# A change to a kernel

A Trainium2 kernel in raw Bass. Each change is traced through the code before it is run; then its result is given, and at the end why.

## The inputs

From the reference program:

~~~python
kernel_name = 'mk_macaron_d1_jaxref_r8_3e8491'
~~~

The reference program's inputs, by name, type and shape:

~~~text
L0_attn_x: float32 [8, 256, 256]
L0_attn_wq_idx: float32 [256, 2048]
L0_attn_wk_idx: float32 [256, 128]
L0_attn_w_iw: float32 [256, 16]
L0_attn_wq: float32 [256, 2048]
L0_attn_wk: float32 [256, 128]
L0_attn_wv: float32 [256, 128]
L0_attn_wo: float32 [2048, 256]
L0_ffn_gate_w: float32 [256, 8]
L0_ffn_w_gate: float32 [8, 256, 176]
L0_ffn_w_up: float32 [8, 256, 176]
L0_ffn_w_down: float32 [8, 176, 256]
L0_ffn_sw_gate: float32 [256, 352]
L0_ffn_sw_up: float32 [256, 352]
L0_ffn_sw_down: float32 [352, 256]
~~~

## The kernel

This version passes the check below. Parts that the changes do not touch are left out, as marked.

~~~python
import numpy as np
import concourse.bass as bass
import concourse.mybir as mybir
from collections import Counter
# ... lines 5 to 10 stand in the diff
NE = 8
HE = 176
NT = 39
BLOCK = 2432
PLACES = ([4608 + BLOCK * e for e in range(8)], [0, 2432, 4864, 8192, 10624, 13056, 16384, 18816])
ROOM = 2176
SPARE = NE * ROOM
BATCHES = (((0, 1), (2, 3)), ((0, 1), (2,), (3,)))
NEG = -1e30
MARK = -3e38
SCALE = float(128) ** -0.5
# ... lines 22 to 28 stand in the diff
        return [("split", q, eh, el) for q in names]
    def norm(key, g, at, eng):
# ... lines 31 to 45 stand in the diff
            if s < len(tasks):
# ... lines 47 to 55 left out
    def sparse(n, fills):
        yield ("turn_x", n, 0)
        yield ("turn_x", n, 1)
        for j in range(NT + 2):
            if j + 4 < NT:
                yield ("fetch", n, j + 4)
            if j < NT:
                yield ("hidden", n, j)
            if 0 <= j - 1 < NT:
                yield ("turn_g", n, j - 1)
            if j >= 2:
                yield ("sink", n, j - 2)
            if j + 2 < NT:
                yield ("turn_x", n, j + 2)
            yield from fills(j)
    def prefetch(n):
        return [("fetch", n, j) for j in range(4)]
# ... lines 73 to 98 stand in the diff
            yield from split("act", "dve", parts[15])
        if (s, late) == (9, 1):
# ... lines 101 to 108 stand in the diff
            if i and i <= len(names):
                yield from split("pool", "pool", names[i - 1])
            if i < len(names):
                yield from bring(names[i])
    yield from sparse(0, fill2)
# ... lines 114 to 140 stand in the diff
            yield ("rough", "a", 4, 8, 4)
# ... lines 142 to 158 left out
    left = []
    def begin_topk(g):
        left.extend((what, g, b, r) for b in range(2) for what, r in [("best", r) for r in range(4)] + [("mask", 0)])
# ... lines 162 to 191 left out
    def prepare(U):
        at = lambda g: [(p, "m1", 4 * g, 4, 4 * g) for p in ("stats", "rough", "moments")]
        if U in (33, 34, 35):
# ... lines 195 to 199 left out
        elif U in (44, 45, 46):
# ... lines 201 to 207 left out
        elif U == 49:
            yield ("logits", 1, 1, 0)
# ... lines 210 to 220 stand in the diff
                yield ("centre", "m1", 2, 8, "act")
            elif U == 60:
                yield ("flip", "m1", 2, 1, 2)
# ... lines 224 to 232 stand in the diff
        idx = gi < NG
        if 0 < u < 14 and idx:
# ... lines 235 to 285 left out
        if U in (34, 36, 38):
# ... lines 287 to 296 left out
    def fill4(s, late):
# ... lines 298 to 302 left out
        if (s, late) == (0, 0):
            yield from norm("m1", 3, 12, "dve")
# ... lines 305 to 328 stand in the diff
    return {"m0": (0, 1, 2, 3), "a": (0, 1, 1, 1), "q": (0, 0, 0, 1), "m1": (4, 5, 0, 1)}[key][g]
# ... lines 330 to 335 left out
    kind = st[0]
# ... lines 337 to 347 left out
    if kind in ("turn_x", "hidden", "turn_g", "sink"):
        return ({"turn_x": 0, "hidden": 2, "turn_g": 4, "sink": 6}[kind] + st[2] % 2,)
    if kind in ("project", "q"):
# ... lines 351 to 353 left out
    if kind in ("l", "scores"):
# ... lines 355 to 357 left out
    if kind in ("values", "flip_p"):
# ... lines 359 to 362 left out
def tally(stages):
    n, at, whole = Counter(), {}, {}
    left = {}
    for st in stages:
        at[st] = dict(n)
        kind = st[0]
        n[kind] += 1
        for b in banks(st):
            n["bank", b] += 1
        if kind == "split":
            n["hi", st[2]] += 1
            n["lo", st[3]] += 1
        if kind == "flip":
            n["flipped", buffer(st[1], st[2])] = 2 * n["flip"]
# ... lines 377 to 395 stand in the diff
    def wait_ge(self, sem, value):
        if value > self.had.get(sem.name, 0):
            self.e.wait_ge(sem, value)
            self.had[sem.name] = value
def macaron_kernel(nc, x, cst_in, row_in, gw_in, wsh_in, wex_in, wqi_in, ws_in, wiw_in, wq_in, wo_in, out):
# ... lines 401 to 404 left out
    u32 = mybir.dt.uint32
    ALU = mybir.AluOpType
# ... lines 407 to 413 stand in the diff
            return stack.enter_context(nc.sbuf_tensor(name, shape, dt))
        def dram(name, shape, dt=f32):
            return nc.dram_tensor(name, shape, dt, kind="Internal").ap()
        def carve(arena, o, shape):
            v = arena[:, o:o + int(np.prod(shape))]
            if len(shape) == 2:
                v = v.rearrange("p (a b) -> p a b", b=shape[1])
            elif len(shape) == 3:
                v = v.rearrange("p (a b c) -> p a b c", b=shape[1], c=shape[2])
            return v
        def f(ap):
# ... lines 425 to 436 stand in the diff
        onesb = sb("onesb", [128, 128], bf16)
        upperb = sb("upperb", [128, 128], bf16)
# ... lines 439 to 445 stand in the diff
        W2 = sb("W2", [128, 2, 16])
        gws = sb("gws", [128, 2, 2 * NE], f32r)
        wiws = sb("wiws", [128, 2, 2 * NH], f32r)
        PA = sb("PA", [128, 2816])
        st6 = sb("st", [128, 16, 6])
# ... lines 451 to 461 stand in the diff
                            ("ST2", (NE,)), ("OC", (2,)), ("MM", (NE, NE)), ("gw", (2, NE)), ("wiw", (2, NH)),
                            ("upper", (128,)), ("ROW", (120,))):
# ... lines 464 to 466 left out
        (LG, O1, O2, EX, MS, T1, T2, m1, m2, k1, m1x, ts8, NTI, NTF, BE, IB, DE, ST2, OC, MM, gw, wiw, upper,
# ... lines 468 to 487 stand in the diff
            W = [PA[:, 2048:2816], A("W", [128, 768])]
# ... lines 489 to 491 left out
            QIH = R1[:, 18944:19200].rearrange("p (b n) -> p b n", b=2)
            QIL = R1[:, 19200:19456].rearrange("p (b n) -> p b n", b=2)
            QH = R1[:, 19456:20480].rearrange("p (r b n) -> p r b n", r=4, b=2)
            QL = R1[:, 20480:21504].rearrange("p (r b n) -> p r b n", r=4, b=2)
            QF = A("QF", [128, 4, 2, 128])
            KF = A("KF", [128, 2, 128])
            KH, KL = A("KH", [128, GT], f32r), A("KL", [128, GT], f32r)
            VH, VL = A("VH", [128, 4, 128], f32r), A("VL", [128, 4, 128], f32r)
            M8 = A("M8", [128, 4, 8])
            NB, SM, RC = (A(q, [128, 2, 4]) for q in ("NB", "SM", "RC"))
            KIH, KIL = A("KIH", [128, GT], f32r), A("KIL", [128, GT], f32r)
            R = A("R", [128, 2, 384])
            IW = A("IW", [128, 4, NH])
# ... lines 505 to 527 stand in the diff
            what, k = name[0], name[-1]
# ... lines 529 to 541 left out
            src, arena = {"wq": (wq_in, R1), "wo": (wo_in, R1[:, 8192:16384])}[what]
# ... lines 543 to 545 left out
        for st in stages:
# ... lines 547 to 551 left out
                held[k] = st[1]
# ... lines 553 to 566 stand in the diff
            return S[f"full{landed[name][0]}"], 16 * landed[name][1]
# ... lines 568 to 570 left out
        LAST = [[st for st in stages if st[0] == "count" and st[1] == m][-1] for m in range(2)]
# ... lines 572 to 577 stand in the diff
            if c < 0:
                return S["bank2"], 0
            return drained(GU[c], 2 + c % 2)
        def x_split(key, g):
            return [drained(FLIP[key, g], b) for b in FLIP[key, g][3:5]]
# ... lines 583 to 850 left out
        def _(e):
# ... lines 852 to 854 left out
            for st in stages:
# ... lines 856 to 867 left out
                elif kind == "centre" and a[3] == "act":
# ... lines 869 to 873 left out
                    elif key == "q":
                        t.wait_ge(S["lo_pool"], n[("lo", "pool")])
                    elif (key, g) == ("m1", 1):
                        t.wait_ge(S["bias"], 16)
                        t.wait_ge(S["acc"], 256)
# ... lines 879 to 885 stand in the diff
                    name = a[0]
                    _, w, dst = weight(name)
                    t.wait_ge(*arrived(name))
                    if name[0] in ("wqi", "sm"):
                        t.wait_ge(S["sink"], NT)
# ... lines 891 to 900 stand in the diff
                    t.wait_ge(S["gu"], 2 * c + 1)
                    t.wait_ge(*tm_done(c - 2))
                    t.wait_ge(S["sink"], n.get("sink", 0))
                    e.activation(MOE[m].SM[:, s % 2, :], PS[s % 2][:, :], ACT.Silu).then_inc(S[f"bank{s % 2}"], 1)
# ... lines 905 to 1014 left out
        def _(e):
            t = Lane(e)
            own = [0]
            wrote = {}
            def then(ins):
                own[0] += 1
                ins.then_inc(S["dve"], 1)
                return own[0]
            def after(value):
                t.wait_ge(S["dve"], value)
            def tt(o, p, q, alu):
                return e.tensor_tensor(o, p, q, alu)
            def ts(o, i, p, q, o1, o2=ALU.bypass):
                return e.tensor_scalar(o, i, p, q, o1, o2) if q is not None else e.tensor_scalar(o, i, p, None, o1)
            for st in stages:
                kind, a, n = st[0], st[1:], at[st]
# ... lines 1031 to 1042 stand in the diff
                    t.wait_ge(S["ghi"], 2)
                    tt(wiws[:, :, NH:2 * NH], wiw, f(wiws[:, :, 0:NH]), ALU.subtract).then_inc(S["gates"], 1)
                elif kind == "stats":
                    key, first_, num, o = a
# ... lines 1047 to 1056 left out
                elif kind in ("rough", "moments"):
                    key, first_, num, o = a
# ... lines 1059 to 1077 left out
                        e.scalar_tensor_tensor(vn, mv[:, q, 0], -1.0, vy, ALU.mult, ALU.mult).then_inc(S["rstd"], 1)
                elif kind == "centre" and a[3] == "dve":
                    key, g, o, _ = a
                    t.wait_ge(S["rstd"], n["moments"])
                    t.wait_ge(S["xt"], n.get(("flipped", buffer(key, g)), 0))
                    if key == "a":
                        t.wait_ge(S["sct1"], 128)
# ... lines 1085 to 1091 stand in the diff
                    name = a[0]
                    _, w, dst = weight(name)
                    t.wait_ge(S["hi_" + a[1]], n.get(("hi", a[1]), 0) + 1)
                    tt(dst[:, w:2 * w], room(name, w), f(dst[:, 0:w]),
                       ALU.subtract).then_inc(S["lo_dve"], 1)
                elif kind == "flip":
                    key, g = a[0:2]
                    H, L = SLOTS[slot(key, g)]
                    for dc, bank in enumerate(a[2:4]):
                        t.wait_ge(S["xh"], 2 * n.get("flip", 0) + 1 + dc)
                        tt(L[:, dc, :], PS[bank][:, :], f(H[:, dc, :]), ALU.subtract).then_inc(S[f"bank{bank}"], 1)
                elif kind == "logits":
                    m, g, bank = a
                    t.wait_ge(S["gate"], n.get("logits", 0) + 1)
# ... lines 1106 to 1112 stand in the diff
                    after(c)
                    tt(LG[:, 4 * g:4 * g + 4, :], LG[:, 4 * g:4 * g + 4, :], two[:, :, 1, :], ALU.add).then_inc(
                        S[f"bank{bank}"], 1)
                elif kind in ("pick", "sel"):
                    m, q = a
                    groups = BATCHES[m][q]
                    o, num = 4 * groups[0], 4 * len(groups)
                    r = slice(o, o + num)
                    across = lambda v: v[:, r].rearrange("p (t o) -> p t o", o=1).to_broadcast([128, num, NE])
# ... lines 1122 to 1182 left out
                    e.tensor_copy(XI[:, 1, r], k1[:, r]).then_inc(S["xi"], 1)
# ... lines 1184 to 1209 left out
                elif kind == "offs":
                    m, bank = a
                    t.wait_ge(S["offp"], m + 1)
                    if m:
                        t.wait_ge(S["hid"], NT)
# ... lines 1215 to 1259 stand in the diff
                    bank = 2 + s % 2
# ... lines 1261 to 1272 left out
                elif kind == "down" and a[2] == 2:
                    m, g, i = a
                    t.wait_ge(S["down"], n.get("down", 0) + 1)
                    for b in range(2):
                        xs = X[:, 4 * g + 2 * b:4 * g + 2 * b + 2, :]
                        y = PS[4 + b][:, :].rearrange("p (t d) -> p t d", d=D)
                        t.wait_ge(S["xres"], max(wrote.get(4 * g + 2 * b, 0), wrote.get(4 * g + 2 * b + 1, 0)))
                        e.scalar_tensor_tensor(xs, y, 0.5, xs, ALU.mult, ALU.add).then_inc(S["xres"], 1)
# ... lines 1281 to 1287 left out
                elif kind == "hidden":
# ... lines 1289 to 1291 left out
                    t.wait_ge(S["sil"], c + 1)
# ... lines 1293 to 1300 stand in the diff
                    t.wait_ge(S["gth"], NT * m + j + 1)
                    tt(MOE[m].GTL[0:88, j % 2, :], PS[bank][0:88, 0:256], f(MOE[m].GTH[0:88, j % 2, :]),
                       ALU.subtract).then_inc(S[f"bank{bank}"], 1)
                elif kind == "sink" and a[1] % 2 == 1:
                    m, j = a
# ... lines 1306 to 1321 stand in the diff
                    for k in range(4):
                        t.wait_ge(S[f"yst{k}"], 16 * len(range(k, NT, 4)))
                elif kind == "second":
                    t.wait_ge(S["y"], 64)
                elif kind == "project":
                    which, g = a
                    c = n.get("project", 0)
                    XH, XL = ((KIH, KIL), (KH, KL))[which]
                    t.wait_ge(S["kh"], c + 1)
                    tt(XL[:, :], PS[0][:, :], f(XH[:, :]), ALU.subtract).then_inc(S["bank0"], 1)
                elif kind == "values":
                    c = n.get("values", 0)
                    for z in range(2):
                        src = PS[3 + z][:, :].rearrange("p (t l n) -> p t l n", t=2, l=2)
# ... lines 1336 to 1437 left out
                elif kind == "wo" and a[0] % 16 >= 14:
# ... lines 1439 to 1441 left out
                    xs = X[:, 4 * g + 2 * b:4 * g + 2 * b + 2, :]
# ... lines 1443 to 1446 left out
        def _(e):
            t = Lane(e)
            own = [0]
            def then(ins):
# ... lines 1451 to 1459 stand in the diff
                    m = a[0]
                    if m == 0:
# ... lines 1462 to 1474 stand in the diff
                    name, eh, el = a
                    _, w, dst = weight(name)
                    if eh == "pool":
# ... lines 1478 to 1486 left out
                        e.tensor_copy(dst[:, 0:w], room(name, w)).then_inc(S["hi_pool"], 1)
                    if el == "pool":
# ... lines 1489 to 1514 stand in the diff
                    t.wait_ge(S["y"], 64)
# ... lines 1516 to 1535 left out
        def _(e):
# ... lines 1537 to 1546 left out
            for st in stages:
# ... lines 1548 to 1555 left out
                elif kind == "bring":
                    src, w, _ = weight(a[0])
# ... lines 1558 to 1563 left out
                elif kind == "zfill":
                    m = a[0]
                    t.wait_ge(S["blank"], m + 1)
                    c = LAST[m]
# ... lines 1568 to 1575 stand in the diff
                        t.wait_ge(S[f"sct{g}"], 128 * (m + 1))
                    t.wait_ge(S["zf"], 144 * (m + 1))
# ... lines 1578 to 1596 stand in the diff
            for g in range(NG):
                t.wait_ge(S[f"out{g}"], 16)
def kernel(**inputs):
# ... lines 1600 to 1609 left out
    down = _np.concatenate([a["ffn_sw_down"], _np.zeros((32, D), a["ffn_sw_down"].dtype)], axis=0).reshape(3, 128, D)
# ... lines 1611 to 1619 left out
    row = _np.concatenate([less.reshape(64), ROOM * _np.arange(NE), NE - _np.arange(NE), _np.diff(PLACES[0]), [0],
                           _np.diff(PLACES[1]), [0], _np.zeros(24)])
# ... lines 1622 to 1627 stand in the diff
        "row_in": row.astype(_np.float32),
# ... lines 1629 to 1647 left out
~~~

## The check

Each version is built for the chip and then run in the instruction-level simulator with its race detector on. The run must end, and the outputs must be finite and agree with the reference within bounds. A version can fail by a data race, a semaphore race, a deadlock, NaN or inf, wrong values, a read of memory that it has not written, or a refusal by the build. The simulator fills memory that was never written with NaN and refuses most reads of bytes that still belong to an earlier tile.

## Change 1, to the kernel above

~~~diff
--- before.py
+++ after.py
@@ -5,6 +5,7 @@
 from contextlib import ExitStack
 T = 2048
 D = 256
+DW = D + 2
 NG = 4
 GT = 512
 NH = 16
@@ -22,7 +23,6 @@
 EPS = 1e-5
 TILES = [(b, h, 384 * b + 128 * h, 128 * (h + 1)) for b in range(2) for h in range(2)]
 def order():
-    pend = []
     def bring(*names):
         return [("bring", q) for q in names]
     def split(eh, el, *names):
@@ -31,15 +31,9 @@
         return [(p, key, 4 * g, 4, at) for p in ("stats", "rough", "moments")] + [("centre", key, g, at, eng)]
     def part(n, q):
         return ("ex", n, q // 2, q % 2)
-    def collect(n, *tiles):
-        pend.extend(tiles)
-        return [("collect", n, i) for i in tiles]
-    def add(n, k):
-        out = [("add", n, i) for i in pend[:k]]
-        del pend[:k]
-        return out
     def scatters(n, *groups):
-        return [("scatter", n, i) for g in groups for i in range(4 * g, 4 * g + 4)]
+        return [st for r in range(2) for g in groups for st in
+                [("tag", n, g, r)] + [("scatter", n, i, r) for i in range(4 * g, 4 * g + 4)]]
     def shared(n, groups, fills):
         tasks = [(g, i) for g in groups for i in range(3)]
         for s in range(len(tasks) + 2):
@@ -73,26 +67,26 @@
     parts = [part(0, q) for q in range(16)]
     yield from [("load", "x0"), ("load", "ident"), ("load", "gw"), ("load", "x1"), ("load", "iw")]
     yield from bring(("sh", 0, 0)) + [("load", "x2"), ("load", "upper"), ("load", "row0"), ("load", "x3")]
-    yield from bring(("sh", 0, 1), ("sh", 0, 2), *parts)
+    yield from bring(("sh", 0, 1), ("sh", 0, 2), *parts[:7])
     yield from [("stats", "m0", 0, 4, 0), ("stats", "m0", 4, 4, 4), ("rough", "m0", 0, 8, 0), ("moments", "m0", 0, 8, 0)]
     yield from split("act", "dve", ("sh", 0, 0)) + [("gates",), ("blank", 0)]
     yield from [("centre", "m0", 0, 0, "act"), ("centre", "m0", 1, 4, "act"), ("stats", "m0", 8, 4, 8)]
-    yield from [("flip", "m0", 0, 6, 7), ("flip", "m0", 1, 4, 5), ("stats", "m0", 12, 4, 12), ("rough", "m0", 8, 8, 8)]
+    yield from [("flip", "m0", 0, 6, 7), ("flip", "m0", 1, 4, 5)] + split("act", "dve", ("sh", 0, 1))
+    yield from [("stats", "m0", 12, 4, 12), ("rough", "m0", 8, 8, 8)]
     yield from [("moments", "m0", 8, 8, 8), ("centre", "m0", 2, 8, "act"), ("centre", "m0", 3, 12, "act")]
-    yield from [("logits", 0, 0, 6), ("logits", 0, 1, 7), ("pick", 0, 0), ("sel", 0, 0)]
+    yield from [("logits", 0, 0, 6), ("logits", 0, 1, 7), ("pick", 0, 0), ("sel", 0, 0), ("shift", 0, 0)]
+    yield from split("act", "dve", ("sh", 0, 2))
     def fill1(s, late):
         if (s, late) == (0, 0):
-            yield from [("count", 0, 0, 3), ("place", 0, 0, 3)] + scatters(0, 0, 1)
-            yield from [("flip", "m0", 2, 4, 5), ("flip", "m0", 3, 6, 7)] + split("act", "dve", ("sh", 0, 1))
+            yield from [("count", 0, 0, 3), ("place", 0, 0, 3), ("choose", 0, 0)] + scatters(0, 0, 1)
+            yield from [("flip", "m0", 2, 4, 5), ("flip", "m0", 3, 6, 7)]
         elif (s, late) == (1, 0):
-            yield from [("logits", 0, 2, 4), ("logits", 0, 3, 5), ("pick", 0, 1), ("sel", 0, 1)]
-            yield from split("act", "dve", ("sh", 0, 2), parts[0])
+            yield from [("logits", 0, 2, 4), ("logits", 0, 3, 5), ("pick", 0, 1), ("sel", 0, 1), ("shift", 0, 1)]
+            yield from split("act", "dve", parts[0])
         elif (s, late) == (2, 0):
-            yield from [("count", 0, 1, 6), ("place", 0, 1, 6)] + scatters(0, 2, 3) + [("tables", 0)]
+            yield from [("count", 0, 1, 6), ("place", 0, 1, 6), ("choose", 0, 1)] + scatters(0, 2, 3) + [("tables", 0)]
         elif (s, late) == (3, 0):
-            yield from [("offs", 0, 7), ("zfill", 0)]
-        elif (s, late) == (6, 0):
-            yield ("slots", 0)
+            yield from [("offs", 0, 7), ("zfill", 0)] + bring(*parts[7:])
         if 2 <= s < 9 and not late:
             yield from split("act", "dve", *parts[2 * s - 3:2 * s - 1])
         if (s, late) == (8, 1):
@@ -101,8 +95,6 @@
             yield from prefetch(0)
     yield from shared(0, [0, 2, 3], fill1)
     def fill2(j):
-        if j == 3:
-            yield ("choose", 0)
         names = [("sm", 0), ("sm", 1)] + [("wqi", k) for k in range(2, 8)]
         if j >= 6 and j % 4 == 2:
             i = (j - 6) // 4
@@ -114,27 +106,25 @@
     def fill3(s, late):
         if not late:
             if s == 0:
-                yield from collect(0, 0, 1, 2, 3)
+                yield from [("read", 0, 0, 0), ("read", 0, 0, 1)]
             rest = [("wqi", 0), ("wqi", 1), ("sm", 2)]
             if s < 3:
                 yield from bring(rest[s])
             if 1 <= s < 4:
                 yield from split("act", "dve", rest[s - 1])
-        elif s >= 2:
-            yield from add(0, 1 if s < 4 else 2)
+        if (s, late) == (2, 1):
+            yield from [("sum", 0, 0, 0), ("sum", 0, 0, 1)]
+        elif (s, late) == (3, 0):
+            yield from [("stats", "a", 0, 4, 0), ("rough", "a", 0, 4, 0), ("moments", "a", 0, 4, 0)]
+        elif (s, late) == (3, 1):
+            yield ("centre", "a", 0, 0, "act")
     yield from shared(0, [1], fill3)
-    yield from norm("a", 0, 0, "dve")
+    yield from [("gain", 0, g, r) for r in range(2) for g in (1, 2, 3)]
     yield ("attention",)
     yield from [("flip", "a", 0, 6, 7), ("project", 0, 0), ("iw", 0), ("qi", 0, 0)]
     def weigh(name):
         return bring(name) + split("pool", "pool", name)
     def early(h):
-        if h == 0:
-            yield from collect(0, 4)
-        if h < 11:
-            yield from collect(0, 5 + h)
-        if 1 <= h < 13:
-            yield from add(0, 1)
         if h in (5, 9):
             yield ("stats", "a", h - 1, 4, h - 1)
         if h == 10:
@@ -210,11 +200,11 @@
         elif U == 50:
             yield ("pick", 1, 0)
         elif U == 51:
-            yield ("sel", 1, 0)
+            yield from [("sel", 1, 0), ("shift", 1, 0)]
         elif U == 53:
-            yield from [("count", 1, 0, 0), ("place", 1, 0, 0)]
+            yield from [("count", 1, 0, 0), ("place", 1, 0, 0), ("choose", 1, 0)]
         elif 54 <= U < 62:
-            yield ("scatter", 1, U - 54)
+            yield from scatters(1, 0, 1)[5 * (U - 54) // 2:5 * (U - 53) // 2]
             if U in (54, 55, 56):
                 yield at(2)[U - 54]
             elif U == 59:
@@ -224,9 +214,9 @@
             elif U == 61:
                 yield ("logits", 1, 2, 0)
         elif U == 62:
-            yield from [("pick", 1, 1), ("sel", 1, 1)]
+            yield from [("pick", 1, 1), ("sel", 1, 1), ("shift", 1, 1)]
         elif U == 63:
-            yield from [("count", 1, 1, 0), ("place", 1, 1, 0)] + scatters(1, 2)
+            yield from [("count", 1, 1, 0), ("place", 1, 1, 0), ("choose", 1, 1)] + scatters(1, 2)
     for U in range(64):
         g, u = divmod(U, 16)
         gi, hi = divmod(U + 34, 16)
@@ -305,24 +295,21 @@
         elif (s, late) == (1, 1):
             yield ("flip", "m1", 3, 6, 7)
         elif (s, late) == (2, 0):
-            yield from [("logits", 1, 3, 6), ("pick", 1, 2), ("sel", 1, 2)]
+            yield from [("logits", 1, 3, 6), ("pick", 1, 2), ("sel", 1, 2), ("shift", 1, 2)]
         elif (s, late) == (3, 0):
-            yield from [("count", 1, 2, 7), ("place", 1, 2, 7)] + scatters(1, 3) + [("tables", 1)]
+            yield from [("count", 1, 2, 7), ("place", 1, 2, 7), ("choose", 1, 2)] + scatters(1, 3) + [("tables", 1)]
         elif (s, late) == (4, 0):
             yield from [("offs", 1, 6), ("zfill", 1)]
-        elif (s, late) == (5, 0):
-            yield ("slots", 1)
         elif (s, late) == (9, 1):
             yield from prefetch(1)
     yield from shared(1, [0, 1, 2], fill4)
-    yield from sparse(1, lambda j: [("choose", 1)] if j == 3 else [])
+    yield from sparse(1, lambda j: [])
+    yield from [("read", 1, g, r) for g in (0, 1) for r in range(2)]
     def fill5(s, late):
-        if late:
-            yield from collect(1, *range(4 * s, min(4 * s + 4, 16)))
-            if s:
-                yield from add(1, 4)
+        if late and s in (2, 3):
+            yield from [("sum", 1, s - 2, 0), ("sum", 1, s - 2, 1), ("read", 1, s, 0), ("read", 1, s, 1)]
     yield from shared(1, [3], fill5)
-    yield from add(1, 16)
+    yield from [("sum", 1, g, r) for g in (2, 3) for r in range(2)]
 def buffer(key, g):
     return {"m0": (0, 1, 2, 3), "a": (1, 1, 1, 1), "q": (4, 4, 4, 4), "m1": (1, 0, 1, 0)}[key][g]
 def slot(key, g):
@@ -377,19 +364,17 @@
         if kind == "centre":
             n["xn", st[4]] += 1
             n["read", st[3]] = (st[4], n["xn", st[4]])
-        if kind == "down" and st[3] == 2 or kind == "add":
-            n["xres"] += 2
+        if kind == "down" and st[3] == 2 or kind == "sum":
+            n["xres"] += 2 if kind == "down" else 1
             if kind == "down":
                 n["emptied"] = n["xres"]
-            g = st[2] if kind == "down" else st[2] // 4
-            left[st[1], g] = left.get((st[1], g), 0) + 1
-            if left[st[1], g] == 5:
-                whole[st[1], g] = n["xres"]
+            whole[st[1], st[2]] = n["xres"]
+            left[st[1], st[2]] = st
         if kind == "wo" and st[1] % 16 >= 14:
             n["xres"] += 1
             n["emptied"] = n["xres"]
             whole["a", st[1] // 16] = n["xres"]
-    return at, whole
+    return at, whole, left
 class Lane:
     def __init__(self, e):
         self.e, self.had = e, {}
@@ -407,7 +392,7 @@
     ACT = mybir.ActivationFunctionType
     AX = mybir.AxisListType
     stages = list(order())
-    at, whole = tally(stages)
+    at, whole, final = tally(stages)
     ctx = ExitStack()
     with ctx:
         def sb(name, shape, dt=f32, stack=ctx):
@@ -425,12 +410,12 @@
             return ap.bitcast(f32)
         X = sb("X", [128, 16, D])
         with ExitStack() as fs:
-            XN23 = sb("XN23", [128, 2, 4, D], f32, fs)
+            XN23 = sb("XN23", [128, 2, 4, DW], f32, fs)
         RT = sb("RT", [128, 7168], f32r)
         RR = sb("RR", [128, 24064], f32r)
         R1 = RR[:, 0:21504]
         stage = sb("stage", [128, 2, 768])
-        xn = sb("xn", [128, 4, D])
+        xn = sb("xn", [128, 4, DW])
         xh = sb("xh", [128, 2, 2, GT], f32r)
         xl = sb("xl", [128, 2, 2, GT], f32r)
         ident = sb("ident", [128, 128])
@@ -439,7 +424,7 @@
         SEL = sb("SEL", [128, 16, NE], bf16)
         TOT = sb("TOT", [128, 4, NE], bf16)
         XI = sb("XI", [128, 2, 16], u32)
-        YI = sb("YI", [128, 2, 16], u32)
+        IDX = sb("IDX", [128, 8], u32)
         OFF = sb("OFF", [1, NT], i32)
         ROWS = sb("ROWS", [1, NT], i32)
         CNTR = sb("CNTR", [1, NE], i32)
@@ -451,11 +436,11 @@
         mv = sb("mv", [128, 16, 2])
         nt = sb("nt", [128, 16, 4])
         PS = [ctx.enter_context(nc.psum_tensor(f"ps{i}", [128, 512], f32)) for i in range(8)]
-        XG = [dram(f"xg{n}", [SPARE + 128, D]) for n in range(2)]
-        YD = [dram(f"yd{n}", [128 * NT, D]) for n in range(2)]
-        XN = carve(PA, 0, (4, D))
+        XG = [dram(f"xg{n}", [SPARE + 128, DW]) for n in range(2)]
+        YR = [dram(f"yr{n}", [2 * T + 128 * NT, D]) for n in range(2)]
+        XN = carve(PA, 0, (4, DW))
         small = {}
-        b = 1024
+        b = 4 * DW
         for name, shape in (("LG", (16, NE)), ("O1", (16, NE)), ("O2", (16, NE)), ("EX", (16, NE)), ("MS", (16, NE)),
                             ("T1", (16, NE)), ("T2", (16, NE)), ("m1", (16,)), ("m2", (16,)), ("k1", (16,)), ("m1x", (16,)),
                             ("ts8", (NE,)), ("NTI", (NE,)), ("NTF", (NE,)), ("BE", (NE,)), ("IB", (NE,)), ("DE", (NE,)),
@@ -468,20 +453,23 @@
          ROW) = small.values()
         less, first, wt = ROW[:, 0:64], ROW[:, 64:72], ROW[:, 72:80]
         steps, pcol, p128 = [ROW[:, 80:88], ROW[:, 88:96]], ROW[:, 96:97], ROW[:, 97:98]
+        token = ROW[:, 98:114]
         class Work:
             def __init__(self, FA, RA):
                 F = lambda o, *shape: carve(FA, o, shape)
-                self.XF = F(0, 2304)
-                self.XS = [F(256 * k, D) for k in range(5)]
-                self.YS = F(1280, 4, D)
-                self.SM, self.TM = F(2304, 2, GT), F(3328, 2, GT)
-                self.S, self.G = F(2304, 2, 176), F(2656, 2, 176)
-                self.GA = F(0, 4, 2, D)
+                self.XF = F(0, 1536)
+                self.XS = [F(DW * k, DW) for k in range(5)]
+                self.YS = F(5 * DW, 4, D)
+                self.blank = F(1536, DW)
+                self.back = F(0, 4, D)
+                o = 5 * DW + 4 * D
+                self.SM, self.TM = F(o, 2, GT), F(o + 1024, 2, GT)
+                self.S, self.G = F(o, 2, 176), F(o + 352, 2, 176)
                 self.GH, self.GL = carve(RA, 0, (3, GT)), carve(RA, 1536, (3, GT))
                 self.XTH, self.XTL = carve(RA, 0, (3, D)), carve(RA, 768, (3, D))
                 self.GTH, self.GTL = carve(RA, 1536, (2, D)), carve(RA, 2048, (2, D))
         with ExitStack() as fs:
-            M0 = Work(sb("FA1", [128, 4352], f32, fs), sb("RA1", [128, 3072], f32r, fs))
+            M0 = Work(sb("FA1", [128, 4362], f32, fs), sb("RA1", [128, 3072], f32r, fs))
         with ExitStack() as fs:
             A = lambda name, shape, dt=f32: sb(name, shape, dt, fs)
             SP = A("SP", [128, 2, 2, 384])
@@ -505,23 +493,24 @@
             I, IM = PA[:, 0:768], PA[:, 768:1536]
             KIF, QIF = carve(PA, 1536, (2, 128)), carve(PA, 1792, (2, 128))
         with ExitStack() as fs:
-            M1 = Work(sb("FA", [128, 4352], f32, fs), sb("RA", [128, 3072], f32r, fs))
+            M1 = Work(sb("FA", [128, 4362], f32, fs), sb("RA", [128, 3072], f32r, fs))
         MOE = [M0, M1]
         SHELF = [stage[:, 0, :], stage[:, 1, :], M0.XF[:, 0:768], M0.XF[:, 768:1536]]
         NORMED = [XN, xn, XN23[:, 0], XN23[:, 1], carve(stage[:].rearrange("p a b -> p (a b)"), 0, (4, D))]
+        BACK = [[[M0.back, XN[:, :, 0:D]]], [[M1.back, XN[:, :, 0:D]], [xn[:, :, 0:D], NORMED[4]]]]
         SLOTS = [(xh[:, k], xl[:, k]) for k in range(2)]
         SLOTS += [(carve(a_, o, (2, GT)), carve(a_, o + 1024, (2, GT)))
-                  for a_, o in ((RT, 2048), (RT, 4096), (RT, 4608), (RR, 21504))]
+                  for a_, o in ((RT, 2064), (RT, 4112), (RT, 4608), (RR, 21504))]
         names = ["x0", "x1", "x2", "x3", "ident", "upper", "gw", "iwl", "row", "full0", "full1", "full2", "full3", "hi_act", "hi_pool",
-                 "lo_dve", "lo_pool", "ones", "upperb", "blank", "rstd", "xn_dve", "xn_act", "xn_pool", "xt", "xh",
-                 "ghi", "gates", "gate", "selected", "cnt", "xi", "cntr", "offc", "offp", "off", "yi", "shifted", "expd", "raised",
+                 "lo_dve", "lo_pool", "ones", "upperb", "blank", "zero", "rstd", "xn_dve", "xn_act", "xn_pool", "xt", "xh",
+                 "ghi", "gates", "gate", "selected", "cnt", "xi", "cntr", "offc", "offp", "off", "shifted", "expd", "raised", "idx",
                  "weights", *(f"sct{g}" for g in range(4)), "zf",
                  "gu", "gh",
                  "gl", "down", "xres", "tx", "xth", "hid", "sil", "tg", "gth", "sink", "kproj", "kf", "kh", "val",
                  "vr", "vh", "vl", "iwp", "qip", "qif", "qih", "lgp", "relu", "acc", "causal", "bias", "qp", "qf", "qh",
                  "sc", "exp", "rc", "scaled", "pt", "pth", "ov", "oh", "y", "dve", "pool",
                  *(f"bank{k}" for k in range(8)), *(f"xs{k}" for k in range(5)), *(f"yst{k}" for k in range(4)),
-                 *(f"ga{k}{r}" for k in range(4) for r in range(2)), *(f"out{g}" for g in range(4))]
+                 *(f"back{k}" for k in range(4)), *(f"gain{g}" for g in range(4)), *(f"out{g}" for g in range(4))]
         S = {q: ctx.enter_context(nc.semaphore(f"s_{q}")) for q in names}
         block = ctx.enter_context(nc.Block())
         def weight(name):
@@ -553,14 +542,17 @@
         def lo_of(name):
             eng, value = stored[name]
             return S["lo_" + eng], value
+        def span(m, q):
+            return slice(4 * BATCHES[m][q][0], 4 * BATCHES[m][q][-1] + 4)
         def fetches(n, j):
             k = j % 5
             return n * len(range(k, NT, 5)) + j // 5 + 1
         def stores(n, j):
             k = j % 4
             return n * len(range(k, NT, 4)) + j // 4 + 1
-        def collects(n, i):
-            return 4 * n + i // 4 + 1
+        def back(m, g, r):
+            k = 2 * (g % 2) + r
+            return BACK[m][g % 2][r], k, 1 + (m + g // 2 if k < 2 else g // 2)
         def room(name, w):
             return SHELF[landed[name][0]][:, 0:w]
         def arrived(name):
@@ -572,6 +564,10 @@
         OFFS = [st for st in stages if st[0] == "offs"]
         PLACED = {(st[1], g): at[st].get("place", 0) + 1 for st in stages if st[0] == "place" for g in BATCHES[st[1]][st[2]]}
         CENTRED = {st[1:3]: (S["xn_" + st[4]], at[st].get(("xn", st[4]), 0) + 1) for st in stages if st[0] == "centre"}
+        WEIGHED = {(st[1], g): at[st].get("choose", 0) + 1 for st in stages if st[0] == "choose"
+                   for g in BATCHES[st[1]][st[2]]}
+        def returned(m, g, r):
+            return YR[m][T * r + 512 * g:T * r + 512 * g + 512, :].rearrange("(t p) d -> p t d", p=128)
         def drained(st, bank):
             return S[f"bank{bank}"], at[st].get(("bank", bank), 0) + 1
         def tm_done(c):
@@ -879,7 +875,7 @@
                     elif (key, g) == ("m1", 2):
                         t.wait_ge(S["sct0"], 256)
                     for i in range(4):
-                        ins = e.activation(NORMED[buffer(key, g)][:, i, :], X[:, 4 * g + i, :], ACT.Identity,
+                        ins = e.activation(NORMED[buffer(key, g)][:, i, 0:D], X[:, 4 * g + i, :], ACT.Identity,
                                            bias=nt[:, o + i, 2:3], scale=nt[:, o + i, 3:4])
                     ins.then_inc(S["xn_act"], 1)
                 elif kind == "split" and a[1] == "act":
@@ -891,10 +887,11 @@
                     elif name[0] == "ex" and name[1] == 1:
                         t.wait_ge(S["y"], 64)
                     copy(dst[:, 0:w], room(name, w)).then_inc(S["hi_act"], 1)
-                elif kind == "choose":
-                    t.wait_ge(S["shifted"], a[0] + 1)
-                    e.activation(EX, EX, ACT.Exp).then_inc(S["expd"], 1)
-                    e.activation(m2, m2, ACT.Exp).then_inc(S["raised"], 1)
+                elif kind == "shift":
+                    r = span(*a)
+                    t.wait_ge(S["shifted"], n.get("shift", 0) + 1)
+                    e.activation(EX[:, r, :], EX[:, r, :], ACT.Exp).then_inc(S["expd"], 1)
+                    e.activation(m2[:, r], m2[:, r], ACT.Exp).then_inc(S["raised"], 1)
                 elif kind == "gu":
                     m, g, i = a
                     s, c = task(st), n.get("gu", 0)
@@ -1031,12 +1028,19 @@
                 def x_ready(key, g):
                     if key == "m0":
                         t.wait_ge(S[f"x{g}"], 16)
+                    elif key == "a" and g:
+                        t.wait_ge(S[f"gain{g}"], 32)
                     else:
                         t.wait_ge(S["xres"], whole[0 if key == "a" else "a", g])
                 if kind == "blank" and a[0] == 0:
                     then(e.memset(TOT[:, 0, :], 0.0))
                     t.wait_ge(S["upper"], 16)
                     e.tensor_copy(upperb[:], upper).then_inc(S["upperb"], 1)
+                if kind == "blank":
+                    m = a[0]
+                    t.wait_ge(S["zero"], m + 1)
+                    t.wait_ge(S["row"], 16 * (m + 1))
+                    ts(MOE[m].blank[:, D + 1:D + 2], pcol, float(4 * T + 128 * NT), None, ALU.add).then_inc(S["blank"], 1)
                 elif kind == "gates":
                     t.wait_ge(S["ghi"], 1)
                     tt(gws[:, :, NE:2 * NE], gw, f(gws[:, :, 0:NE]), ALU.subtract).then_inc(S["gates"], 1)
@@ -1085,7 +1089,7 @@
                     elif key == "m1":
                         t.wait_ge(S["sct1"], 256)
                     for i in range(4):
-                        ins = e.tensor_scalar(NORMED[buffer(key, g)][:, i, :], X[:, 4 * g + i, :], mv[:, o + i, 0:1],
+                        ins = e.tensor_scalar(NORMED[buffer(key, g)][:, i, 0:D], X[:, 4 * g + i, :], mv[:, o + i, 0:1],
                                               nt[:, o + i, 3:4], ALU.subtract, ALU.mult)
                     ins.then_inc(S["xn_dve"], 1)
                 elif kind == "split" and a[2] == "dve":
@@ -1106,7 +1110,7 @@
                     if m:
                         t.wait_ge(S["lgp"], 128)
                         t.wait_ge(S["bias"], 16)
-                        t.wait_ge(S["weights"], 1)
+                        t.wait_ge(S["weights"], 2)
                     two = PS[bank][:, 0:64].rearrange("p (t k e) -> p t k e", k=2, e=NE)
                     t.wait_ge(S["dve"], own[0])
                     c = then(e.tensor_copy(LG[:, 4 * g:4 * g + 4, :], two[:, :, 0, :]))
@@ -1215,45 +1219,31 @@
                         t.wait_ge(S["xs3"], 16 * fetches(0, 38))
                     ts(OFF[:], PS[bank][0:1, 0:NT], float(PLACES[m][0]), None, ALU.add).then_inc(S["off"], 1)
                     e.tensor_copy(ROWS[:], PS[bank][0:1, 64:64 + NT]).then_inc(S[f"bank{bank}"], 1)
-                elif kind == "slots":
-                    m = a[0]
-                    spread = DE.rearrange("p (o e) -> p o e", o=1).to_broadcast([128, 16, NE])
-                    starts = first.rearrange("p (o e) -> p o e", o=1).to_broadcast([128, 16, NE])
-                    if m:
-                        for k in range(4):
-                            for r in range(2):
-                                t.wait_ge(S[f"ga{k}{r}"], 64)
+                elif kind == "shift":
+                    r = span(*a)
+                    num = r.stop - r.start
+                    across = lambda v: v[:, r].rearrange("p (t o) -> p t o", o=1).to_broadcast([128, num, NE])
                     after(own[0])
-                    c = then(tt(MS, MS, starts, ALU.subtract))
+                    c = then(tt(m2[:, r], m2[:, r], m1[:, r], ALU.subtract))
                     after(c)
-                    c = then(tt(MS, MS, spread, ALU.add))
-                    after(c)
-                    c1 = then(tt(T1, MS, O1, ALU.mult))
-                    c2 = then(tt(T2, MS, O2, ALU.mult))
-                    after(c1)
-                    c1 = then(e.tensor_reduce(m1x, T1, AX.X, ALU.add))
-                    after(c2)
-                    c2 = then(e.tensor_reduce(k1, T2, AX.X, ALU.add))
-                    after(c1)
-                    then(e.tensor_copy(YI[:, 0, :], m1x))
-                    after(c2)
-                    e.tensor_copy(YI[:, 1, :], k1).then_inc(S["yi"], 1)
+                    tt(EX[:, r, :], LG[:, r, :], across(m1), ALU.subtract).then_inc(S["shifted"], 1)
                 elif kind == "choose":
                     m = a[0]
-                    t.wait_ge(S["yi"], m + 1)
-                    across = lambda v: v.rearrange("p (t o) -> p t o", o=1).to_broadcast([128, 16, NE])
-                    c = then(tt(m2, m2, m1, ALU.subtract))
+                    r = span(*a)
+                    after(own[0])
+                    t.wait_ge(S["xi"], n["place"])
+                    if m:
+                        for g in range(4):
+                            t.wait_ge(S[f"sct{g}"], 128)
+                    t.wait_ge(S["expd"], n.get("choose", 0) + 1)
+                    c = then(e.tensor_reduce(k1[:, r], EX[:, r, :], AX.X, ALU.add))
                     after(c)
-                    tt(EX, LG, across(m1), ALU.subtract).then_inc(S["shifted"], 1)
-                    t.wait_ge(S["expd"], m + 1)
-                    c = then(e.tensor_reduce(k1, EX, AX.X, ALU.add))
+                    c = then(e.reciprocal(k1[:, r], k1[:, r]))
                     after(c)
-                    c = then(e.reciprocal(k1, k1))
+                    c = then(ts(W2[:, 0, r], k1[:, r], 0.5, None, ALU.mult))
                     after(c)
-                    c = then(ts(W2[:, 0, :], k1, 0.5, None, ALU.mult))
-                    after(c)
-                    t.wait_ge(S["raised"], m + 1)
-                    tt(W2[:, 1, :], W2[:, 0, :], m2, ALU.mult).then_inc(S["weights"], 1)
+                    t.wait_ge(S["raised"], n.get("choose", 0) + 1)
+                    tt(W2[:, 1, r], W2[:, 0, r], m2[:, r], ALU.mult).then_inc(S["weights"], 1)
                 elif kind == "gu":
                     m, g, i = a
                     s, c = task(st), n.get("gu", 0)
@@ -1293,8 +1283,9 @@
                     t.wait_ge(S["tg"], c - 1)
                     if j == 0:
                         t.wait_ge(*tm_done(n["gu"] - 1))
-                    tt(MOE[m].G[:, j % 2, :], MOE[m].S[:, j % 2, :], PS[bank][:, 176:352],
-                       ALU.mult).then_inc(S[f"bank{bank}"], 1)
+                    t.wait_ge(S[f"xs{j % 5}"], 16 * fetches(m, j))
+                    e.scalar_tensor_tensor(MOE[m].G[:, j % 2, :], MOE[m].S[:, j % 2, :], MOE[m].XS[j % 5][:, D:D + 1],
+                                           PS[bank][:, 176:352], ALU.mult, ALU.mult).then_inc(S[f"bank{bank}"], 1)
                 elif kind == "turn_g":
                     m, j = a
                     bank = 4 + j % 2
@@ -1306,16 +1297,15 @@
                     t.wait_ge(S["sink"], NT * m + j + 1)
                     t.wait_ge(S[f"yst{j % 4}"], 16 * (stores(m, j) - 1))
                     e.tensor_copy(MOE[m].YS[:, j % 4, :], PS[7][:, 0:256]).then_inc(S["bank7"], 1)
-                elif kind == "add":
-                    m, i = a
-                    k = i % 4
-                    t.wait_ge(S["weights"], m + 1)
-                    for r in range(2):
-                        t.wait_ge(S[f"ga{k}{r}"], 16 * collects(m, i))
-                        t.wait_ge(S["xres"], wrote.get(i, 0))
-                        e.scalar_tensor_tensor(X[:, i, :], MOE[m].GA[:, k, r, :], W2[:, r, i:i + 1], X[:, i, :],
-                                               ALU.mult, ALU.add).then_inc(S["xres"], 1)
-                        wrote[i] = n.get("xres", 0) + r + 1
+                elif kind == "sum":
+                    m, g, r = a
+                    src, k, fill = back(m, g, r)
+                    xs = X[:, 4 * g:4 * g + 4, :]
+                    t.wait_ge(S[f"back{k}"], 16 * fill)
+                    t.wait_ge(S["xres"], max(wrote.get(4 * g + i, 0) for i in range(4)))
+                    tt(xs, xs, src, ALU.add).then_inc(S["xres"], 1)
+                    for i in range(4):
+                        wrote[4 * g + i] = n["xres"] + 1
                 elif kind == "attention":
                     t.wait_ge(S["down"], n["down"])
                     t.wait_ge(S["gth"], NT)
@@ -1451,9 +1441,6 @@
                 own[0] += 1
                 ins.then_inc(S["pool"], 1)
                 t.wait_ge(S["pool"], own[0])
-            def gather(dst, src, idx):
-                return e.indirect_dma_start(out=dst, out_offset=None, in_=src,
-                                            in_offset=bass.IndirectOffsetOnAxis(ap=idx, axis=0))
             for st in stages:
                 kind, a, n = st[0], st[1:], at[st]
                 if kind == "blank":
@@ -1462,13 +1449,13 @@
                         e.memset(onesb[:], 1.0).then_inc(S["ones"], 1)
                     else:
                         t.wait_ge(S["y"], 64)
-                    e.memset(MOE[m].YS[:, 3, :], 0.0).then_inc(S["blank"], 1)
+                    e.memset(MOE[m].blank, 0.0).then_inc(S["zero"], 1)
                 elif kind == "centre" and a[3] == "pool":
                     key, g, o, _ = a
                     t.wait_ge(S["rstd"], n["moments"])
                     t.wait_ge(S["xt"], n.get(("flipped", buffer(key, g)), 0))
                     for i in range(4):
-                        ins = e.tensor_scalar(NORMED[buffer(key, g)][:, i, :], X[:, 4 * g + i, :], mv[:, o + i, 0:1],
+                        ins = e.tensor_scalar(NORMED[buffer(key, g)][:, i, 0:D], X[:, 4 * g + i, :], mv[:, o + i, 0:1],
                                               nt[:, o + i, 3:4], ALU.subtract, ALU.mult)
                     ins.then_inc(S["xn_pool"], 1)
                 elif kind == "split":
@@ -1489,26 +1476,45 @@
                         t.wait_ge(S["hi_" + eh], n.get(("hi", eh), 0) + 1)
                         e.tensor_tensor(dst[:, w:2 * w], room(name, w), f(dst[:, 0:w]),
                                         ALU.subtract).then_inc(S["lo_pool"], 1)
+                elif kind == "tag":
+                    m, g, r = a
+                    rows = NORMED[buffer(f"m{m}", g)]
+                    t.wait_ge(*CENTRED[f"m{m}", g])
+                    t.wait_ge(S["weights"], WEIGHED[m, g])
+                    t.wait_ge(S["row"], 16 * (m + 1))
+                    if r:
+                        t.wait_ge(S[f"sct{g}"], 128 * m + 64)
+                    then(e.tensor_copy(rows[:, :, D], W2[:, r, 4 * g:4 * g + 4]))
+                    then(e.tensor_scalar(rows[:, :, D + 1], token[:, 4 * g:4 * g + 4], float(T * r), None, ALU.add))
                 elif kind == "scatter":
-                    m, i = a
+                    m, i, r = a
                     g = i // 4
                     t.wait_ge(S["xi"], PLACED[m, g])
-                    t.wait_ge(*CENTRED[f"m{m}", g])
-                    for k in range(2):
-                        e.indirect_dma_start(
-                            out=XG[m], out_offset=bass.IndirectOffsetOnAxis(ap=XI[:, k, i:i + 1], axis=0),
-                            in_=NORMED[buffer(f"m{m}", g)][:, i % 4, :], in_offset=None).then_inc(S[f"sct{g}"], 16)
-                elif kind == "collect":
-                    m, i = a
-                    k = i % 4
-                    for b in range(4):
-                        t.wait_ge(S[f"yst{b}"], 16 * (m + 1) * len(range(b, NT, 4)))
-                    t.wait_ge(S["yi"], m + 1)
-                    t.wait_ge(S["sink"], NT * (m + 1))
-                    if i >= 4:
-                        t.wait_ge(S["xres"], at["add", m, i - 4]["xres"] + 2)
-                    for r in range(2):
-                        gather(MOE[m].GA[:, k, r, :], YD[m], YI[:, r, i:i + 1]).then_inc(S[f"ga{k}{r}"], 16)
+                    e.indirect_dma_start(
+                        out=XG[m], out_offset=bass.IndirectOffsetOnAxis(ap=XI[:, r, i:i + 1], axis=0),
+                        in_=NORMED[buffer(f"m{m}", g)][:, i % 4, :], in_offset=None).then_inc(S[f"sct{g}"], 16)
+                elif kind == "turn_x":
+                    m, j = a
+                    t.wait_ge(S[f"xs{j % 5}"], 16 * fetches(m, j))
+                    if j >= 8:
+                        t.wait_ge(S[f"yst{j % 4}"], 16 * stores(m, j - 8))
+                    e.tensor_scalar(IDX[:, j % 8:j % 8 + 1], pcol, float(2 * T + 128 * j), MOE[m].XS[j % 5][:, D + 1:DW],
+                                    ALU.add, ALU.min).then_inc(S["idx"], 1)
+                elif kind == "sink":
+                    m, j = a
+                    t.wait_ge(S["idx"], NT * m + j + 1)
+                    t.wait_ge(*drained(st, 6 + j % 2))
+                    e.indirect_dma_start(
+                        out=YR[m], out_offset=bass.IndirectOffsetOnAxis(ap=IDX[:, j % 8:j % 8 + 1], axis=0),
+                        in_=MOE[m].YS[:, j % 4, :], in_offset=None).then_inc(S[f"yst{j % 4}"], 16)
+                elif kind == "gain":
+                    m, g, r = a
+                    for k in range(4):
+                        t.wait_ge(S[f"yst{k}"], 16 * len(range(k, NT, 4)))
+                    t.wait_ge(S["xres"], whole[m, g])
+                    if r:
+                        t.wait_ge(S[f"gain{g}"], 16)
+                    e.dma_start(X[:, 4 * g:4 * g + 4, :], returned(m, g, r), accum_op=ALU.add).then_inc(S[f"gain{g}"], 16)
                 elif kind == "attention":
                     t.wait_ge(S["down"], n["down"])
                 elif kind == "second":
@@ -1568,8 +1574,8 @@
                     t.wait_ge(*drained(c, c[3]))
                     for x_ in range(NE):
                         row = e.value_load(CNTR[0:1, x_:x_ + 1], min_val=0, max_val=SPARE - 128)
-                        e.dma_start(XG[m][bass.ds(row, 128), :], MOE[m].YS[:, 3, :]).then_inc(S["zf"], 16)
-                    e.dma_start(XG[m][SPARE:SPARE + 128, :], MOE[m].YS[:, 3, :]).then_inc(S["zf"], 16)
+                        e.dma_start(XG[m][bass.ds(row, 128), :], MOE[m].blank).then_inc(S["zf"], 16)
+                    e.dma_start(XG[m][SPARE:SPARE + 128, :], MOE[m].blank).then_inc(S["zf"], 16)
                 elif kind == "fetch":
                     m, j = a
                     for g in range(4):
@@ -1578,19 +1584,29 @@
                     t.wait_ge(*drained(OFFS[m], OFFS[m][2]))
                     if j >= 5:
                         t.wait_ge(S["tx"], NT * m + j - 4)
+                        t.wait_ge(S["idx"], NT * m + j - 4)
+                        t.wait_ge(*drained(("hidden", m, j - 5), 2 + (j - 5) % 2))
                     if j == 0 and m == 0:
                         for name in landed:
                             if landed[name][0] >= 2:
                                 t.wait_ge(*lo_of(name))
                     row = e.value_load(ROWS[0:1, j:j + 1], min_val=0, max_val=SPARE)
                     e.dma_start(MOE[m].XS[j % 5], XG[m][bass.ds(row, 128), :]).then_inc(S[f"xs{j % 5}"], 16)
-                elif kind == "sink":
-                    m, j = a
-                    t.wait_ge(*drained(st, 6 + j % 2))
-                    e.dma_start(YD[m][128 * j:128 * j + 128, :], MOE[m].YS[:, j % 4, :]).then_inc(S[f"yst{j % 4}"], 16)
-                if kind in ("down", "add") and st[1] == 1:
-                    g = st[2] if kind == "down" else st[2] // 4
-                    if (kind == "add" or st[3] == 2) and whole[1, g] == n["xres"] + 2:
+                elif kind == "read":
+                    m, g, r = a
+                    dst, k, fill = back(m, g, r)
+                    for q in range(4):
+                        t.wait_ge(S[f"yst{q}"], 16 * (m + 1) * len(range(q, NT, 4)))
+                        t.wait_ge(S[f"sct{q}"], 128 * (m + 1))
+                    t.wait_ge(S["idx"], NT * (m + 1))
+                    t.wait_ge(S["sink"], NT * (m + 1))
+                    t.wait_ge(*drained(("hidden", m, NT - 1), 2 + (NT - 1) % 2))
+                    if g > 1:
+                        t.wait_ge(S["xres"], at["sum", m, g - 2, r]["xres"] + 1)
+                    e.dma_start(dst, returned(m, g, r)).then_inc(S[f"back{k}"], 16)
+                if kind in ("down", "sum") and st[1] == 1:
+                    g = st[2]
+                    if final[1, g] == st:
                         t.wait_ge(S["xres"], whole[1, g])
                         e.dma_start(out[512 * g:512 * g + 512, :].rearrange("(t p) d -> p t d", p=128),
                                     X[:, 4 * g:4 * g + 4, :]).then_inc(S[f"out{g}"], 16)
@@ -1622,6 +1638,7 @@
     row = _np.broadcast_to(row, (128, 120)).copy()
     row[:, 96] = _np.arange(128)
     row[:, 97] = 128 * _np.arange(128)
+    row[:, 98:114] = _np.arange(128)[:, None] + 128 * _np.arange(16)[None, :]
     arrays = {
         "x_in": a["attn_x"].reshape(T, D),
         "cst_in": _np.concatenate([_np.eye(128), _np.triu(_np.ones((128, 128)), 1)], axis=1).astype(_np.float32),
~~~

### Trace

1. The hunks in order.
- DW = 258. `pend`, `collect` and `add` go. `scatters` becomes, per r and group, one `tag` and four scatters.
- The opening brings `parts[:7]`, the rest after `zfill`. `shift` and `choose` move into batches, `slots` goes.
- fill3/fill5 and the tail use `read` and `sum`, and `gain` is added. "a" group 0 is centred on ACT.
- `tally` returns the last X writer as `final`.
- XN, xn and XN23 widen. YI becomes IDX [128,8], and YD becomes YR with 2T+128·NT rows. `small` starts at 1032.
- Work is laid out again with `blank` and `back`. RT slots move to 2064 and 4112. Semaphores `zero`, `idx`, `back*`, `gain*` replace `yi`, `ga*`.
- DVE: blank tag, shift, choose, weighted hidden, sum. Pool: tag, turn_x index, indirect sink, gain. Sync: fetch waits, read, output.
- ROW columns 98:114 hold tokens.

2. Layout of Work. XS slots end at 5·258 = 1290, YS is 1290..2314, SM 2314..3338, TM 3338..4362, equal to the FA width. `blank` is 1536..1794, inside YS. Can a sink overwrite it while zfill reads it? `fetch` waits `zf` at 144·(m+1), nine DMAs of 16, and every sink follows a fetch. The shelf uses XF 0..1536, below `blank`; fetch 0 waits `lo_of` for names in shelf slots 2 and 3. Both overlaps are ordered.

3. PA. XN ends at 1032. LG to T2 take 896 (1928), four vectors take 64 (1992), seven of 8 take 56 (2048), then OC, MM, gw, wiw, upper and ROW end at 2410, under 2816. XN23 is 2064 floats, matching slot 2 at 2064; slot 3 ends at 6160, under 7168. The weight destinations in RT are left out. The widened SBUF buffers each grow by tens of bytes a partition.

4. NORMED[4] as a `read` target: is it 258 wide against a 256-wide source? It is still `carve(..., (4, D))`, so the shapes agree. XN and xn are sliced `0:D`. The q centre writes `0:D`, also legal.

5. Softmax. For (0,0), `shift` waits its own earlier work, writes m2, waits c, then writes EX with `shifted`. ACT waits n+1, takes both exps, and raises `expd` and `raised`. `choose` overwrites k1 only after `xi >= n["place"]`, here 1, so the XI copy has finished. There are five shifts and five chooses, in order. For m=1, `choose` waits every sct at 128, so no m0 tag still reads W2. Logits for m=1 wait `weights` 2, the two m0 batches. Whether `place` uses EX or m2 as scratch is left out.

6. Tags. r=0 writes weight and token, and each `then` waits for completion. Four scatters give 64. r=1 waits `128*m + 64`; no r=1 scatter has been issued, so only the r=0 ones meet it. The second four bring 128, the value the unchanged waits use. Centres write `0:D`, tags write D and D+1, after `CENTRED`.

7. m=1 slices. The 20 stages are cut 0:2, 2:5, ..., 17:20 for U=54..61. Group 0's last five are indices 10..14, finished at U=59, before `centre m1 2` is yielded. That ACT centre waits `sct0` 256, and Pool does not depend on it first. No cycle.

8. ACT centre for "a" group 0 writes xn, which m0 group 1 scattered from. Does ACT wait `sct1` as DVE does? Its branch's first five lines are left out. A `read` issued earlier waits all sct at 128 on sync; `sum` waits `back`, x_ready waits `xres`, and the centre waits `rstd` after moments. If the ACT centre too waits `rstd` there, that chain orders the write whatever the other hidden lines say.

9. blank. Pool memsets and raises `zero`; DVE waits it and `row`, then writes column D+1 with p+13184 and raises `blank`. For m=0, row0 is loaded before the brings that stall. For m=1 DVE now needs `y` 64 through `zero`; the place of ("blank", 1) is left out. The Pool branch already holds its own queue there until `y` is 64.

10. Indices. Real rows carry token + 2048r, below 4096. Padding gives min(4096+128j+p, a blank tag of at least 13184) = 4096+128j+p, at most 9087 of 9088 rows. Each token and rank occurs once, so the first 4096 rows are all written, and a spare tile gets its own rows. Is padding always initialised? zfill writes 128 rows past each count, and ROOM holds 2048+128. ROW's 120 columns contain 98:114. A [P,1] scalar on Pool with a u32 output is SBUF only; values are exact in fp32.

11. IDX and yst. At j=8 Pool reuses IDX slot 0 after `yst0 >= 16*stores(m,0)`. Store 4 on the same semaphore has been issued. Could its partial counts meet the wait, as the Trainium skill's DMA page warns for two in flight? For odd slots, DVE copies YS for j-4 only after store j-8 reached its full count, and Pool waits `drained` before issuing, so the two never overlap. ACT's even sink is left out; it reuses the same YS slot and needs the same wait. At j=38 the slot is 6 and store 30 is required. Round m=1 follows gain's waits on all yst.

12. XS reuse. Fetch 5 waits tx 1, idx 1 and hidden 0's bank 2. At step j, fetch j+4 requires hidden j-1 and idx j, both yielded earlier. DVE hidden j waits the fetch, and reads weight, S and one PSUM operand; the single PSUM input is legal for VectorE. Multiplying G before the linear down product preserves the sum.

13. Reads. `back` covers XS 0..1024; sync waits yst, idx, sink and hidden 38, so all readers are past. Fills: m0 g0 is 1, m1 g0 is 2, m1 g2 is 3; k=2,3 take 1 and 2. read(1,2,r) waits sum(1,0,r)'s xres. One DMA is in flight per back semaphore.

14. Gains. An accumulating DMA from GpSimd is what the Trainium skill requires. r=1 waits `gain` 16, so the two accumulates into one group never overlap. `whole[0,g]` covers down; stats for "a" groups 1..3 wait 32. With `add` gone, DVE's `wrote` still orders sum r=1 after r=0.

15. Output. `final[1,g]` is sum(1,g,1), and its xres value is waited before the store. In fill5, s runs 0..4, so s=2 and 3 both occur; groups 2 and 3 are summed at the end. The semaphore list totals 118.

16. Sync order. Seven parts plus three sh make ten brings; the last frees on splits by s=2. `zfill` at (3,0) follows scatters from (2,0), and `parts[7:]` follow it, before part 7 is split at s=5. Brings wait for splits yielded later, but these waits close no cycle.

17. Weighing: no printed line yields a fault. The riskiest new access is the reused IDX and YS under indirect stores, closed for odd tiles by DVE's `yst` wait and Pool's `drained`. The remaining doubt lies in left-out lines: blank 1's place, RT contents and the PE slices of 258-wide rows. The forecast is a pass.

Verdict before the run: it passes the check (chance of passing: 77 in 100).

### Result

The version passed the check. It also gave the right result on a Trainium2 chip.

## Why change 1 passed

A near version failed with a data race:

~~~text
RaceCondition: Single-core race (core 0)
WRITE(yr0) without proper synchronization with prior op WRITE(yr0) that updates s_yst0 to 160, but this WRITE only waited on s_yst0 >= 144. Both are SDMA packets (numbered per (queue, engine) ring, over the whole run, in the order their producers registered them): prior is packet #68 on SWDGE queue 0 (qPoolDynamic) engine 3; current is packet #69 on SWDGE queue 0 (qPoolDynamic) engine 0: different SDMA engines of one queue, and nothing but a waited semaphore orders packets across engines. Remedy: wait the earlier DMA's semaphore before issuing the later one, or keep every packet of one destina [cut]
[cut]
~~~

From that version to this one:

~~~diff
--- before.py
+++ after.py
@@ -438,5 +438,5 @@
         PS = [ctx.enter_context(nc.psum_tensor(f"ps{i}", [128, 512], f32)) for i in range(8)]
         XG = [dram(f"xg{n}", [SPARE + 128, DW]) for n in range(2)]
-        YR = [dram(f"yr{n}", [2 * T + 128, D]) for n in range(2)]
+        YR = [dram(f"yr{n}", [2 * T + 128 * NT, D]) for n in range(2)]
         XN = carve(PA, 0, (4, DW))
         small = {}
@@ -1041,5 +1041,5 @@
                     t.wait_ge(S["zero"], m + 1)
                     t.wait_ge(S["row"], 16 * (m + 1))
-                    ts(MOE[m].blank[:, D + 1:D + 2], pcol, float(2 * T), None, ALU.add).then_inc(S["blank"], 1)
+                    ts(MOE[m].blank[:, D + 1:D + 2], pcol, float(4 * T + 128 * NT), None, ALU.add).then_inc(S["blank"], 1)
                 elif kind == "gates":
                     t.wait_ge(S["ghi"], 1)
@@ -1499,5 +1499,6 @@
                     if j >= 8:
                         t.wait_ge(S[f"yst{j % 4}"], 16 * stores(m, j - 8))
-                    e.tensor_copy(IDX[:, j % 8:j % 8 + 1], MOE[m].XS[j % 5][:, D + 1:DW]).then_inc(S["idx"], 1)
+                    e.tensor_scalar(IDX[:, j % 8:j % 8 + 1], pcol, float(2 * T + 128 * j), MOE[m].XS[j % 5][:, D + 1:DW],
+                                    ALU.add, ALU.min).then_inc(S["idx"], 1)
                 elif kind == "sink":
                     m, j = a
~~~

The riskiest place is the indirect store of each expert tile into `YR`. A real row goes to its token's row below 4096, and each token and rank occurs once. A padding row must also go somewhere. The line `e.tensor_scalar(IDX[:, j % 8:j % 8 + 1], pcol, float(2 * T + 128 * j), ..., ALU.add, ALU.min)` sends it to 4096+128j+p, because a blank tag is at least 13184 and so always larger. Those rows differ for every tile, and j=38 ends at 9087 of 9088 rows. No two stores in one pass share a row, so stores on different `yst` semaphores need no order between them.

The near version tagged blanks `float(2 * T)` plus p and copied the tag straight into `IDX`, so padding of every tile hit the same 128 rows. Its message names two writes of `yr0`: the prior one raises `s_yst0` to 160, which is the store of tile 36, while the current one had waited only for 144, the store of tile 32. The current one is likely tile 37, on `yst1`. The message says nothing but a waited semaphore orders packets across engines, and the Trainium skill's DMA page says the same of two DMAs. Within one slot, the wait for `16 * (stores(m, j) - 1)` before the `YS` copy keeps one store in flight; it is printed for DVE's odd tiles, while the lines for the even tiles are left out, and the 144 in the message fits the same wait for tile 36.

The trace in hindsight. Step 10 decided it: "4096+128j+p, at most 9087 of 9088 rows", with "a spare tile gets its own rows". It reached the disjoint rows without naming the cross-slot race they prevent; step 11 looked only at stores sharing a `yst` semaphore. The layout sums, 2410 in PA, 4362 in the work area and 118 semaphores, recount correctly. Steps 3, 5, 8, 9 and 11 touched left-out lines: the RT destinations, `place`'s scratch, the ACT centre's first lines, the position of the second blank, and the even sink. The simulator pass and the right chip result leave no failure from these in the runs made.

To carry over. When contiguous stores become indirect stores with several in flight, check that padding rows of different tiles also get distinct destinations, since separate slot semaphores do not order writes to a shared dump row.
